# A change to a kernel

A Trainium2 kernel in raw Bass. Each change is traced through the code before it is run; then its result is given, and at the end why.

## The inputs

The reference program's inputs, by name, type and shape:

~~~text
L0_attn_x: float32 [8, 512, 256]
L0_attn_ln_w: float32 [2, 256]
L0_attn_ln_b: float32 [2, 256]
L0_attn_in_proj_w: float32 [2, 1160, 256]
L0_attn_conv_w: float32 [2, 640, 4]
L0_attn_conv_b: float32 [2, 640]
L0_attn_dt_bias: float32 [2, 8]
L0_attn_A_log: float32 [2, 8]
L0_attn_D: float32 [2, 8]
L0_attn_rms_w: float32 [2, 512]
L0_attn_out_proj_w: float32 [2, 256, 512]
L0_ffn_gate_w: float32 [256, 8]
L0_ffn_gate_b: float32 [8]
L0_ffn_w1: float32 [8, 256, 2048]
L0_ffn_b1: float32 [8, 2048]
L0_ffn_w2: float32 [8, 1024, 256]
L0_ffn_b2: float32 [8, 256]
~~~

## The kernel

This version passes the check below. Parts that the changes do not touch are left out, as marked.

~~~python
from contextlib import ExitStack
import concourse.bass as bass
from concourse import mybir
F32 = mybir.dt.float32
F16 = mybir.dt.float16
I32 = mybir.dt.int32
U32 = mybir.dt.uint32
ALU = mybir.AluOpType
ACT = mybir.ActivationFunctionType
AX = mybir.AxisListType
P = 128
NB, T, D = 8, 512, 256
# ... lines 13 to 22 left out
NE, FF = 8, 1024
NF = FF // P
NTOK = NB * T
NTILE = NTOK // P
W1N, W2N = KD * 2 * FF, NF * D
WEX = W1N + W2N
S1, S2 = 16.0, 32.0
SG = 1.0 / S1
# ... lines 31 to 33 left out
WB = 3
NJ = (2 * NTOK) // P + NE - 1
NJ += -NJ % WB
NJT = NJ + WB
LG = NK
CLEAR_STEPS = 10
CLEAR = (NJ - NTILE) // CLEAR_STEPS
assert CLEAR * CLEAR_STEPS == NJ - NTILE
# ... lines 42 to 50 left out
def at_least(eng, sem, count):
    if isinstance(count, int) and count <= 0:
        return
    eng.wait_ge(sem, count)
class Chain:
    def __init__(self, eng, sem, per, unit):
        self.eng, self.sem, self.base, self.per, self.n = eng, sem, per * unit, per, 0
# ... lines 58 to 63 left out
def quarter(n):
    a, b = n * WEX // 4, (n + 1) * WEX // 4
    cuts = [a, W1N, b] if a < W1N < b else [a, b]
    return [(u, v, S1 if v <= W1N else S2) for u, v in zip(cuts, cuts[1:])]
class Step:
    def __init__(self, u, half, layer, parity, fills, half_base, first=False, last=False, s3=False):
        self.u, self.h, self.layer, self.q = u, half, layer, parity
# ... lines 71 to 93 left out
def schedule(eng, body, prologue, epilogue):
    prologue(Step(-1, -1, 0, 1, FIRST, 0))
    body(Step(0, 0, 0, 0, PLAIN, 7, first=True))
    with eng.Fori(0, 3) as i:
# ... lines 98 to 102 left out
    with eng.Fori(0, 2) as i:
# ... lines 104 to 108 left out
def build(nc, x, w_in, conv_w, conv_b, ln_w, ln_b, dt_bias, a_log, d_skip, rms_w, w_out,
# ... lines 110 to 114 left out
    answer = nc.dram_tensor("answer", [NJ * P, D], F32, kind="Internal").ap()
    ctx = ExitStack()
    with ctx:
        def sb(name, shape, dt=F32):
            return ctx.enter_context(nc.sbuf_tensor(name, shape, dt))
        def sem(name):
            return ctx.enter_context(nc.semaphore(name))
# ... lines 122 to 132 left out
        jrow = sb("jrow", [P, NJT])
        jdum = sb("jdum", [P, NJT])
        jrow_i = sb("jrow_i", [P, NJT], I32)
        jdum_i = sb("jdum_i", [P, NJT], I32)
# ... lines 137 to 139 left out
        arena = sb("arena", [P, ARENA])
        def carver():
            at = [0]
            def carve(*shape, dt=F32, peek=False):
                n = 1
                for s in shape:
                    n *= s
                if dt is F16:
                    n //= 2
                ap = arena[:, at[0]:at[0] + n]
                assert at[0] + n <= ARENA, at[0] + n
                if not peek:
                    at[0] += n
                if dt is not F32:
                    ap = ap.bitcast(dt)
                if len(shape) == 2:
                    ap = ap.rearrange("p (a b) -> p a b", a=shape[0])
                elif len(shape) == 3:
                    ap = ap.rearrange("p (a b c) -> p a b c", a=shape[0], b=shape[1])
                elif len(shape) == 4:
                    ap = ap.rearrange("p (a b c d) -> p a b c d", a=shape[0], b=shape[1], c=shape[2])
                return ap
            return carve
        carve = carver()
# ... lines 164 to 191 left out
        wout_raw.append(carve(NCT, D, peek=True))
# ... lines 193 to 206 left out
        g = carve(2, NH, HD)
        ob = carve(2, NK, D)
        x1b = carve(2, NK, D)
        carve = carver()
        w_raw = carve(WEX)
        w_split = carve(2, 2, WEX, dt=F16)
        b1a, b1v = carve(NE, 2 * NF), carve(NE, NF)
        b2a = carve(NE, D)
# ... lines 215 to 221 stand in the diff
        behind, shift = carve(NTILE, NE - 1), carve(NTILE)
        rows_u = carve(NTILE, 2)
        nt, end = carve(NE), carve(NE)
        tcmp = carve(NE, NTILE)
        j128 = carve(NTILE)
        cmp_, cmp_nt = carve(NJT, NE), carve(NJT, NE)
        ej, stj, usedj, tmpj = carve(NJT), carve(NJT), carve(NJT), carve(NJT)
        plan_f = carve(3 * NJT + 2 * NE + WB)
        plan_i = carve(3 * NJT + 2 * NE + WB, dt=I32)
# ... lines 231 to 242 left out
        pa = [ctx.enter_context(nc.psum_tensor(f"pa{i}", [P, T], F32)) for i in range(2)]
        pe_ = [ctx.enter_context(nc.psum_tensor(f"pe{i}", [P, T], F32)) for i in range(2)]
        pt = ctx.enter_context(nc.psum_tensor("pt", [P, T], F32))
        pm = ctx.enter_context(nc.psum_tensor("pm", [P, T], F32))
        py = ctx.enter_context(nc.psum_tensor("py", [P, T], F32))
        pz = ctx.enter_context(nc.psum_tensor("pz", [P, T], F32))
        CBT, BTR, CS = pm[:, 0:P], pm[:, P:P + DS], pm[:, P + DS:P + DS + 3 * NH]
        OUT = pm[:, T - D:T]
# ... lines 251 to 293 left out
        scattered = [sem("scattered0"), sem("scattered1")]
        c_dve1, c_dve2, c_dve3 = sem("c_dve1"), sem("c_dve2"), sem("c_dve3")
        c_act, c_prep, c_pool = sem("c_act"), sem("c_prep"), sem("c_pool")
        hop = sem("hop")
        plan_done = sem("plan_done")
        padded = sem("padded")
        w_raw_in = sem("w_raw_in")
        w_have = sem("w_have")
# ... lines 302 to 308 stand in the diff
        late_w = sem("late_w")
        xq_in = [sem(f"xq_in{i}") for i in range(WB)]
        f_t_full, f_t_free = sem("f_t_full"), sem("f_t_free")
        f_full = [sem(f"f_full{i}") for i in range(4)]
        silu_done = [sem("silu_done0"), sem("silu_done1")]
        act_done = sem("act_done")
        o_full, o_ready = sem("o_full"), sem("o_ready")
        ans_out = [sem(f"ans_out{i}") for i in range(WB)]
        c_plan = sem("c_plan")
        idx_ready = sem("idx_ready")
        x1_back = sem("x1_back")
        low_sum = sem("low_sum")
        got = [sem("got0"), sem("got1")]
        f_sum, f_var, f_rs, f_out = sem("f_sum"), sem("f_var"), sem("f_rs"), sem("f_out")
        f_scale = sem("f_scale")
        cleared = sem("cleared")
        low_rows = sem("low_rows")
        low_got = sem("low_got")
        out_done = [sem("out_done0"), sem("out_done1")]
# ... lines 328 to 334 stand in the diff
            return ap.unsqueeze(2).to_broadcast([ap.shape[0], NH, HD])
        block = ctx.enter_context(nc.Block())
        @block.sync
        def _(sp):
            def turned(v):
                if v == 0:
                    return 1, 1
                return 0, 1 + 6 * v if v <= 10 else 69 + 8 * (v - 11)
            def load_hln(w):
                q = w % 2
                if w >= 2:
                    bank, fills = turned(w - 2)
                    sp.wait_ge(a_full[bank], fills)
                if w < NB:
                    sp.dma_start(hln[:, q], rows(x, w)).then_inc(hln_in[q], 16)
                else:
                    b = min(w - NB, NB - 1)
                    sp.wait_ge(stored[b % 2], 16 * (b // 2 + 1) + 16)
                    sp.dma_start(hln[:, q], rows(h1, b)).then_inc(hln_in[q], 16)
            load_hln(0)
            n_params = [0]
            def param(dst, src):
                sp.dma_start(dst, src).then_inc(params, 16)
# ... lines 358 to 376 left out
            sp.wait_ge(consts, N_CONSTS)
            for s in range(2):
                row = DUMMY + (2 + s) * P
                sp.dma_start(queue[row:row + P, :], zeros[:, :]).then_inc(stored[s], 16)
            for u in range(MAMBA_UNITS + 1):
                q = u % 2
                if u < MAMBA_UNITS:
                    at_least(sp, h_ready, u - 1)
                    if u >= 2:
                        sp.wait_ge(hx_out[q], 16 * (min(u - 2, NB - 2 + q) // 2 + 1))
                    sp.dma_start(hres[:, q], rows(x, u) if u < NB else rows(hx, u - NB)).then_inc(hres_in[q], 16)
                if 1 <= u <= NB:
                    sp.wait_ge(h_ready, u)
                    sp.dma_start(rows(h1, u - 1), ob[:, 1 - q]).then_inc(stored[1 - q], 16)
                    sp.wait_ge(hx_ready, u)
                    sp.dma_start(rows(hx, u - 1), hres[:, 1 - q]).then_inc(hx_out[1 - q], 16)
                if 2 <= u < 2 + CLEAR_STEPS:
                    a, b = NTILE + (u - 2) * CLEAR, NTILE + (u - 1) * CLEAR
                    sp.dma_start(answer[a * P:b * P, :].rearrange("(j p) d -> p j d", p=P),
                                 zeros[:, :].unsqueeze(1).to_broadcast([P, CLEAR, D])).then_inc(cleared, 16)
                if u > NB:
                    b = u - 1 - NB
                    sp.wait_ge(x1_ready, b + 1)
                    sp.dma_start(x1_rows[b * T:(b + 1) * T, :].rearrange("(k p) d -> p k d", p=P),
# ... lines 401 to 403 left out
            sp.wait_ge(plan_done, 1)
            for e in range(NE):
                end_e = sp.value_load(plan_i[0:1, 3 * NJT + e:3 * NJT + e + 1], min_val=0, max_val=NTOK)
                sp.dma_start(queue[bass.ds(end_e + e * QROWS, P), :], zeros[:, :]).then_inc(padded, 16)
            sp.wait_ge(padded, 16 * NE)
            for s in range(2):
                sp.wait_ge(scattered[s], 16 * 2 * NK * (NB // 2) + 16)
                sp.wait_ge(stored[s], 16 * NB + 16)
            def load_rows(i, r):
                row = sp.value_load(plan_i[0:1, bass.ds(WB * i + r, 1)], min_val=0, max_val=DUMMY + (WB - 1) * P)
                sp.dma_start(xq[:, r % WB], queue[bass.ds(row, P), :]).then_inc(xq_in[r % WB], 16)
            sp.wait_ge(cleared, 16 * CLEAR_STEPS)
            for r in range(WB):
                load_rows(0, r)
            sp.dma_start(b1a, b1).then_inc(bias_in, 16)
# ... lines 419 to 428 stand in the diff
                sp.dma_start(out[bass.ds((2 * i + q) * T, T), :].rearrange("(k p) d -> p k d", p=P),
                             fin[:, q]).then_inc(out_done[q], 16)
            with sp.Fori(0, NB // 2) as i:
                for q in range(2):
                    store_out(i, q)
            for q in range(2):
                sp.wait_ge(out_done[q], 16 * (NB // 2))
        @block.tensor
        def _(pe):
            def fill(st, name, product):
                bank, before = st.fill(name)
                at_least(pe, a_free[bank], before)
                product(pa[bank]).then_inc(a_full[bank], 1)
# ... lines 442 to 481 left out
            def s3_fill(st, name):
# ... lines 483 to 491 left out
                elif name == "lg":
                    for n in ("t0", "t1"):
                        bank, before = st.fill(n)
                        pe.wait_ge(a_free[bank], before + 1)
# ... lines 496 to 514 left out
            def chunk_a(c):
# ... lines 516 to 520 left out
                at_least(pe, pt_free, c.use("a"))
# ... lines 522 to 524 left out
                at_least(pe, pm_free, c.use("a"))
# ... lines 526 to 530 left out
                for h in range(2):
                    at_least(pe, e_free, 2 * n - 1 + h)
                    pe.matmul(pe_[h][:, :], tri_gt[:, :],
                              tri_a[:, c.kq, 4 * h:4 * h + 4, :].rearrange("p h t -> p (h t)"),
                              start=True, stop=True).then_inc(seg_full, 1)
            def chunk_z(c):
                pe.wait_ge(z_free, c.u6 + 2 * c.k - 1)
                pe.matmul(pz[:, :], cT[0:DS, c.q, c.k * P:(c.k + 1) * P],
                          state[0:DS, (c.k - 1) % 2].rearrange("p h d -> p (h d)"),
                          start=True, stop=True).then_inc(z_full, 1)
            def chunk_b(c):
# ... lines 542 to 544 left out
                at_least(pe, y_free, n)
# ... lines 546 to 548 left out
                if k < NK - 1:
                    pe.wait_ge(xw_ready, 3 * c.u + k + 1)
                    at_least(pe, z_free, u6 + 2 * k)
                    pe.wait_ge(pm_read, n + 1)
                    pe.matmul(pz[0:DS, :], bs[:, kq, :], xw[:, kq].rearrange("p h d -> p (h d)"),
# ... lines 554 to 598 left out
                do_fills(st, ["ln0", "ln1"] * s1)
                chunk_d(c[3])
                do_fills(st, ["z3"] * s1)
            def prologue(st):
                do_fills(st, FIRST[:-1])
                chunk_a(Chunk(st, NK))
                do_fills(st, FIRST[-1:])
            pe.wait_ge(consts, N_CONSTS)
# ... lines 607 to 637 stand in the diff
                            for n, (hl, x, d) in enumerate(passes):
                                ins = pe.matmul(bank[:, f * P:(f + 1) * P], w_split[:, p, hl, d * 2 * FF + col:d * 2 * FF + col + P],
                                                x[:, r, d, :], start=(n == 0), stop=(n == len(passes) - 1))
                        ins.then_inc(f_full[full], 1)
            def result(i, r, p):
                b = r % WB
                pe.wait_ge(o_ready, WB * i + (r + 1))
                for half in range(2):
                    pe.wait_ge(act_done, 2 * (WB * i + r) + half + 1)
                    passes = [(hl, a, f) for f in range(4 * half, 4 * half + 4) for hl, a in ((0, acth), (0, actl), (1, acth))]
                    for n, (hl, a, f) in enumerate(passes):
                        ins = pe.matmul(py[:, 0:D], a[:, b, f, :], part(p, hl, W1N + f * D, D),
                                        start=(half == 0 and n == 0), stop=(half == 1 and n == len(passes) - 1))
                ins.then_inc(o_full, 1)
# ... lines 652 to 684 stand in the diff
            def wait_fill(st, name):
                bank, before = st.fill(name)
                e.wait_ge(a_full[bank], before + 1)
                return bank, before
            def ln_out(st, name):
                bank, _ = wait_fill(st, name)
                d, ahead = int(name[2]), not (st.u == -1 and len(name) == 3) if isinstance(st.u, int) else True
                w, wq = (st.u + 2, st.q) if ahead else (0, 0)
                e.sem_inc(hop, 1)
                for dst in (uT[:, wq, 0, d, :], uf[:, d, :]):
                    ins = e.activation(dst, pa[bank][:, :], ACT.Identity,
                                       scale=lnw[:, bass.ds(w, 1), d], bias=lnb[:, bass.ds(w, 1), d])
                ins.then_inc(a_free[bank], 1)
            def spread(st, k):
                q, m = (st.q + k // NK) % 2, 4 * st.u + k
                at_least(e, seg_full, 2 * (m - 1))
                if k == NK:
                    e.wait_ge(a_ready, st.u + 2)
                for h in range(NH):
                    ins = e.activation(tri_a[:, k % 2, h], tri_le[:, :], ACT.Copy, scale=a_s[:, q, k % NK, h:h + 1])
                ins.then_inc(tri_ready, 1)
            def conv_first(st, c):
                idx = CONV_ORDER.index(c)
                l, m, mq = st.next_layer, 5 * (st.u + 1) + idx, (1 - st.q + idx) % 2
                bank, _ = wait_fill(st, c)
                at_least(e, xc_done, m - 1)
                ct = int(c[1])
                e.activation(acc[:, mq], pa[bank][:, :], ACT.Identity, scale=cw[:, l, ct, TAPS - 1:TAPS],
                             bias=cb[:, l, ct:ct + 1]).then_inc(acc_init, 1)
            def conv_tanh(st, c):
                idx = CONV_ORDER.index(c)
                mq = (1 - st.q + idx) % 2
                bank, before = st.fill(c)
                e.wait_ge(a_free[bank], before + 1)
                e.activation(th[:, mq], acc[:, mq], ACT.Tanh).then_inc(tanh_ready, 1)
            def z_tanh(st, k):
                bank, _ = wait_fill(st, f"z{k}")
                if k >= 2:
                    b2_, before = st.fill(f"z{k - 2}")
                    e.wait_ge(a_free[b2_], before + 1)
                e.activation(zt[:, k % 2], pa[bank][:, :], ACT.Tanh, scale=0.5 / S1).then_inc(zt_ready, 1)
            def softplus(st):
# ... lines 727 to 730 left out
                e.activation(l1, e1, ACT.Ln, bias=1.0).then_inc(sp_ln, 1)
            def chunk_a(c):
                n, kq = c.n, c.kq
                e.wait_ge(pt_full, c.use("a") + 1)
                at_least(e, xd_ready, n - 1)
                e.activation(xs[:, kq].rearrange("p h d -> p (h d)"), pt[:, :], ACT.Copy).then_inc(pt_free, 1)
                e.wait_ge(pm_full, c.use("a") + 1)
                e.activation(ex[:, kq].rearrange("p s h -> p (s h)"), CS, ACT.Exp)
                e.activation(bs[:, kq], BTR, ACT.Copy).then_inc(pm_read, 1)
                at_least(e, m_done, n - 1)
                for h in range(2):
                    e.wait_ge(seg_full, 2 * n + h + 1)
                    e.activation(decay[:, kq, 4 * h:4 * h + 4].rearrange("p h t -> p (h t)"), pe_[h][:, :],
                                 ACT.Exp).then_inc(e_free, 1)
            def chunk_c(c):
                q, n, kq = c.q, c.n, c.kq
                e.wait_ge(pt_full, c.use("o") + 1)
                e.activation(gT[:, kq, 0].rearrange("p c t -> p (c t)"), pt[:, :], ACT.Copy, scale=SG).then_inc(gh_ready, 1)
                e.wait_ge(g_ready, n + 1)
                at_least(e, ss_ready, n)
                e.activation(junk, g[:, kq].rearrange("p h d -> p (h d)"), ACT.Square,
                             accum_out=ss[:, q, c.k:c.k + 1]).then_inc(ss_ready, 1)
            def chunk_d(c):
# ... lines 754 to 756 left out
                e.activation(ob[:, c.q, c.k, :], OUT, ACT.Copy, scale=1.0 / S2).then_inc(pm_free, 1)
            def x1_out(st, d):
                bank, _ = wait_fill(st, f"t{d}")
                e.activation(x1T[:, d, :], pa[bank][:, :], ACT.Copy).then_inc(a_free[bank], 1)
# ... lines 761 to 763 left out
            def high_parts(n):
                if n == 0:
                    e.wait_ge(w_raw_in, 64)
                for a, b, scale in quarter(n):
                    ins = e.activation(w_split[:, 0, 0, a:b], w_raw[:, a:b], ACT.Copy, scale=scale)
# ... lines 769 to 850 left out
            e.wait_ge(params, 16 * N_PARAMS)
            e.activation(aneg, aneg, ACT.Exp).then_inc(c_prep, 1)
            def high_weights(l):
                e.activation(win[:, l, 0], win_raw[:, l], ACT.Copy, scale=S1).then_inc(high_w, 1)
                e.wait_ge(c_prep, 3 + l)
                e.activation(wout[:, l, 0], wout_raw[l], ACT.Copy).then_inc(high_w, 1)
            high_weights(0)
# ... lines 858 to 880 stand in the diff
            for r in range(WB):
                tile(0, r)
            with e.Fori(1, NJ // WB) as i:
                for r in range(WB):
                    tile(i, r)
            def normalise(i, first):
                for q in range(2):
# ... lines 888 to 892 left out
                    e.sem_inc(hop, 1)
                    for k in range(LG):
                        ins = e.activation(fin[:, q, k], fsum[:, q, k], ACT.Identity, scale=frs[:, q, k:k + 1],
                                           bias=fnb[:, q, k:k + 1])
                    ins.then_inc(f_out, 1)
            normalise(0, True)
            with e.Fori(1, NB // 2) as i:
                normalise(i, False)
        @block.vector
        def _(dve):
            def ln_stats(w, hw, wq):
# ... lines 904 to 908 left out
                dve.sem_inc(hop, 1)
# ... lines 910 to 914 left out
            def ln_apply(w, wq):
                dve.wait_ge(ln_rs, w + 1)
                for k in range(NK):
                    ins = dve.tensor_scalar(hln[:, wq, k, :], hln[:, wq, k, :], mv[:, k, 0:1], rs[:, k:k + 1],
                                            ALU.subtract, ALU.mult)
                ins.then_inc(ln_done, 1)
            def wait_fill(st, name):
                bank, before = st.fill(name)
                dve.wait_ge(a_full[bank], before + 1)
                return bank, before
            def u_low(w, wq, d, bank, fills):
                dve.wait_ge(a_free[bank], fills)
                dve.tensor_tensor(uT[:, wq, 1, d, :], uf[:, d, :], uT[:, wq, 0, d, :], ALU.subtract).then_inc(ul_ready, 1)
            def u_lows(st):
                for d in range(KD):
                    bank, before = st.fill(f"ln{d}")
                    u_low(st.u + 2, st.q, d, bank, before + 1)
            def g_low(c):
                dve.wait_ge(gh_ready, c.n + 1)
                dve.scalar_tensor_tensor(gT[:, c.kq, 1].rearrange("p c t -> p (c t)"), pt[:, :], SG,
                                         gT[:, c.kq, 0].rearrange("p c t -> p (c t)"), ALU.mult,
                                         ALU.subtract).then_inc(pt_free, 1)
            def dt_first(st):
                l, v = st.next_layer, st.u + 1
                bank, _ = wait_fill(st, "dt")
                src = pa[bank][:, 0:NK * NH].rearrange("p (k h) -> p k h", k=NK)
                ins = dve.scalar_tensor_tensor(dtr, src, 1.0 / S1, dtb[:, l].unsqueeze(1).to_broadcast([P, NK, NH]),
# ... lines 942 to 951 left out
            def taps(st, c, ch):
                idx, ct, l = CONV_ORDER.index(c), int(c[1]), st.next_layer
                m, mq = 5 * (st.u + 1) + idx, (1 - st.q + idx) % 2
                bank, _ = st.fill(c)
                dve.wait_ge(acc_init, m + 1)
                for s in range(1, TAPS):
                    ins = dve.scalar_tensor_tensor(acc[:, mq, s:T], pa[bank][:, 0:T - s],
# ... lines 959 to 973 left out
            def z_gate(st, k):
                vq = 1 - st.q
                bank, _ = st.fill(f"z{k}")
                dve.wait_ge(zt_ready, 4 * (st.u + 1) + k + 1)
                dve.scalar_tensor_tensor(zs[:, vq, k, :], zt[:, k % 2], 1.0, pa[bank][:, :], ALU.add,
                                         ALU.mult).then_inc(a_free[bank], 1)
            def end_a(st):
                dve.wait_ge(ss_ready, 4 * st.u)
                dve.tensor_scalar(sve, ss[:, 1 - st.q], 1.0 / (4 * S1 * S1 * DI), EPS, ALU.mult, ALU.add).then_inc(sve_ready, 1)
# ... lines 983 to 998 left out
            def chunk_mix(c):
# ... lines 1000 to 1002 left out
                at_least(dve, y_full, n - 1)
                dve.tensor_tensor(mix[:, kq], decay[:, kq], cbm[:, kq].unsqueeze(1).to_broadcast([P, NH, P]),
                                  ALU.mult).then_inc(m_done, 1)
            def chunk_b1(c):
                if c.k > 0:
                    dve.wait_ge(z_full, c.u6 + 2 * c.k)
                    dve.tensor_tensor(y1[:, c.kq], pz.rearrange("p (h d) -> p h d", h=NH), over_p(ex[:, c.kq, 0]),
                                      ALU.mult).then_inc(z_free, 1)
            def chunk_b2(c):
                n, k, kq = c.n, c.k, c.kq
                dve.wait_ge(y_full, n + 1)
                at_least(dve, g_ready, n - 1)
# ... lines 1015 to 1022 left out
                if k < NK - 1:
                    dve.wait_ge(z_full, c.u6 + 2 * k + 1)
                    new = pz[0:DS].rearrange("p (h d) -> p h d", h=NH)
# ... lines 1026 to 1030 left out
            def s3_stats(st):
# ... lines 1032 to 1037 left out
                dve.sem_inc(hop, 1)
# ... lines 1039 to 1043 left out
            def s3_apply(st):
                wq = 1 - st.q
                dve.wait_ge(r_rs, st.u - NB)
                before = st.h - 1 if wq == 1 else st.h
                dve.wait_ge(stored[wq], 16 * before + 16)
                dve.wait_ge(scattered[wq], 128 * (before - 4) + 16)
                for k in range(NK):
                    ins = dve.tensor_scalar(x1b[:, wq, k, :], ob[:, wq, k, :], rmv[:, k, 0:1], rrs[:, k:k + 1],
                                            ALU.subtract, ALU.mult)
                ins.then_inc(x1_ready, 1)
            def s3_top(st, ch):
                bank, before = wait_fill(st, "lg")
                src = pa[bank][:, 0:NK * NE].rearrange("p (k e) -> p k e", k=NK)
                dve.tensor_tensor(logit, src, gb.unsqueeze(1).to_broadcast([P, NK, NE]), ALU.add).then_inc(a_free[bank], 1)
                dve.wait_ge(a_free[bank], before + 1)
                dve.sem_inc(hop, 1)
# ... lines 1060 to 1062 left out
                dve.sem_inc(hop, 1)
# ... lines 1064 to 1066 left out
                dve.tensor_tensor(gap, top8[:, :, 1], top8[:, :, 0], ALU.subtract).then_inc(gap_ready, 1)
# ... lines 1068 to 1072 left out
            def s3_place(st, ch):
                bank, before = wait_fill(st, "rk")
                wq = 1 - st.q
                rank = pa[bank][:, 0:NK * NE].rearrange("p (k e) -> p k e", k=NK)
                total = pa[bank][:, NK * NE:2 * NK * NE].rearrange("p (k e) -> p k e", k=NK)
# ... lines 1078 to 1085 left out
                dve.wait_ge(a_free[bank], before + 1)
# ... lines 1087 to 1096 left out
                dve.tensor_copy(route[:, bass.ds(NK * (st.u - (NB + 1)), NK), :], pw)
# ... lines 1098 to 1174 left out
            def low_parts(n):
                dve.wait_ge(high0, n + 1)
                for a, b, scale in quarter(n):
                    ins = dve.scalar_tensor_tensor(w_split[:, 0, 1, a:b], w_raw[:, a:b], scale, w_split[:, 0, 0, a:b],
                                                   ALU.mult, ALU.subtract)
                if n == 3:
                    ins.then_inc(w_have, 1)
            def prologue(st):
                ch1 = Chain(dve, c_dve2, S1_LINKS, 0)
                for d in range(KD):
                    bank, before = st.fill(f"ln{d}")
                    u_low(0, 0, d, bank, before + 1)
# ... lines 1187 to 1199 left out
                for d in range(KD):
                    bank, before = st.fill(f"ln{d}n")
                    u_low(1, 1, d, bank, before + 1)
# ... lines 1203 to 1220 left out
            dve.tensor_scalar(cw, cw, 0.5 / S1, None, ALU.mult)
            dve.tensor_scalar(cb, cb, 0.5, None, ALU.mult)
            dve.tensor_scalar(rmsw, rmsw, S2 / (2 * S1 * SG), None, ALU.mult).then_inc(c_prep, 1)
# ... lines 1224 to 1229 left out
            def low_weights(l, done):
                dve.wait_ge(high_w, 2 * l + 1)
                dve.scalar_tensor_tensor(win[:, l, 1], win_raw[:, l], S1, win[:, l, 0], ALU.mult, ALU.subtract)
                dve.wait_ge(high_w, 2 * l + 2)
                dve.tensor_tensor(wout[:, l, 1], wout_raw[l], wout[:, l, 0], ALU.subtract).then_inc(done, 1)
# ... lines 1235 to 1238 left out
            def step(ins):
                at[0] += 1
                ins.then_inc(c_plan, 1)
                dve.wait_ge(c_plan, at[0])
            def cells(ap, n=NJT):
                return ap.unsqueeze(2).to_broadcast([1, n, NE])
            jr, jd = jrow[0:1, :], jdum[0:1, :]
            row_f, e_f = plan_f[0:1, 0:NJT], plan_f[0:1, NJT:2 * NJT]
# ... lines 1247 to 1253 stand in the diff
            step(dve.tensor_copy(end[0:1, 0:1], nt[0:1, 0:1]))
            for e in range(1, NE):
                step(dve.tensor_tensor(end[0:1, e:e + 1], end[0:1, e - 1:e], nt[0:1, e:e + 1], ALU.add))
            step(dve.tensor_tensor(cmp_[0:1], cells(jr), end[0:1].unsqueeze(1).to_broadcast([1, NJT, NE]), ALU.is_ge))
            dve.tensor_reduce(e_f, cmp_[0:1, :, 0:NE - 1], AX.X, ALU.add)
            dve.tensor_scalar(usedj[0:1], cmp_[0:1, :, NE - 1], -1.0, 1.0, ALU.mult, ALU.add)
            step(dve.tensor_tensor(cmp_nt[0:1], cmp_[0:1], nt[0:1].unsqueeze(1).to_broadcast([1, NJT, NE]), ALU.mult))
            dve.tensor_reduce(stj[0:1], cmp_nt[0:1], AX.X, ALU.add)
# ... lines 1262 to 1272 stand in the diff
            step(dve.scalar_tensor_tensor(tmpj[0:1], e_f, float(QROWS), tmpj[0:1], ALU.mult, ALU.add))
            step(dve.tensor_tensor(tmpj[0:1], tmpj[0:1], jd, ALU.subtract))
            step(dve.tensor_tensor(tmpj[0:1], tmpj[0:1], usedj[0:1], ALU.mult))
            dve.tensor_copy(plan_f[0:1, 3 * NJT + NE:3 * NJT + 2 * NE], end[0:1, :])
            step(dve.tensor_tensor(usedj[0:1, 0:NJ], jrow[0:1, 0:NJ], end[0:1, NE - 2:NE - 1].to_broadcast([1, NJ]),
                                   ALU.is_lt))
            dve.tensor_reduce(plan_f[0:1, 3 * NJT + 2 * NE:], usedj[0:1, 0:NJ].rearrange("p (g r) -> p r g", r=WB),
                              AX.X, ALU.add)
            step(dve.tensor_tensor(row_f, tmpj[0:1], jd, ALU.add))
            dve.tensor_copy(plan_i[0:1, :], plan_f[0:1, :]).then_inc(plan_done, 1)
            step(dve.tensor_scalar(moved, nt[:, 0:NE - 1], float(P), -float(QROWS), ALU.mult, ALU.add))
            for s in range(2):
                step(dve.tensor_tensor(behind, route[:, :, 2 + s].unsqueeze(2).to_broadcast([P, NTILE, NE - 1]),
                                       qbase[:, 1:NE].unsqueeze(1).to_broadcast([P, NTILE, NE - 1]), ALU.is_ge))
                step(dve.tensor_tensor(behind, behind, moved.unsqueeze(1).to_broadcast([P, NTILE, NE - 1]), ALU.mult))
                step(dve.tensor_reduce(shift, behind, AX.X, ALU.add))
                step(dve.tensor_tensor(rows_u[:, :, s], route[:, :, 2 + s], shift, ALU.add))
# ... lines 1290 to 1293 left out
            step(dve.tensor_tensor(rows_lh[:, 1], row1, row2, ALU.max))
            dve.tensor_copy(slot_low, rows_lh[:, 0]).then_inc(low_rows, 1)
            for s, (first, second) in enumerate(((keep, swap), (swap, keep))):
                dve.tensor_tensor(w_part, first, route[:, :, 0], ALU.mult)
                step(dve.tensor_tensor(w_lh[:, :, s], second, route[:, :, 1], ALU.mult))
                step(dve.tensor_tensor(w_lh[:, :, s], w_lh[:, :, s], w_part, ALU.add))
            dve.sem_inc(low_rows, 1)
            dve.sem_inc(o_ready, 1)
            def rows_low(i, r):
# ... lines 1303 to 1327 stand in the diff
                dve.wait_ge(o_full, WB * i + (r + 1))
                if not first:
                    dve.wait_ge(ans_out[b], 16 * i)
                dve.sem_inc(hop, 1)
                dve.scalar_tensor_tensor(yt[:, b], py[:, 0:D], 1.0 / (S1 * S2),
                                         b2a[:, bass.ds(ex_, 1), :].rearrange("p o d -> p (o d)"),
# ... lines 1334 to 1357 stand in the diff
                dve.tensor_copy(slot_c[:, q], rows_lh[:, 1, bass.ds(LG * (2 * i + q), LG)]).then_inc(idx_ready, 1)
            def finish(i, q, ahead):
                ch = Chain(dve, c_fin, 4, 2 * i + q)
                ch.link(dve.tensor_copy(wv[:, q], w_lh[:, bass.ds(LG * (2 * i + q), LG), :]))
                dve.wait_ge(got[q], 16 * LG * (i + 1))
                dve.sem_inc(hop, 1)
                if ahead:
                    slots(i + 1, q)
                for k in range(LG):
                    low = got_low[:, bass.ds(LG * (2 * i + q) + k, 1), :].rearrange("p o d -> p (o d)")
# ... lines 1368 to 1374 left out
                dve.sem_inc(hop, 1)
# ... lines 1376 to 1389 left out
            with dve.Fori(1, NB // 2 - 1) as i:
# ... lines 1391 to 1395 left out
        def _(pool):
# ... lines 1397 to 1408 left out
            pool.iota(jrow_i[:, :], [[1, NJT]], base=0, channel_multiplier=0)
            next_(pool.iota(jdum_i[:, :], [[0, NJT // WB], [P, WB]], base=DUMMY, channel_multiplier=0))
# ... lines 1411 to 1414 left out
            pool.tensor_scalar(qbase[:, :], jrow[:, 0:NE], float(QROWS), 0.0, ALU.mult, ALU.add)
            pool.tensor_scalar(count[:, :], jrow[:, 0:NE], float(QROWS), 0.0, ALU.mult, ALU.add)
# ... lines 1417 to 1424 left out
            pool.sem_inc(consts, 1)
# ... lines 1426 to 1433 left out
            def split(e):
                p = e % 2
                for n in range(4):
                    for a, b, scale in quarter(n):
                        raw, high, low = w_raw[:, a:b], w_split[:, p, 0, a:b], w_split[:, p, 1, a:b]
                        pool.tensor_scalar(high, raw, scale, 0.0, ALU.mult, ALU.add)
                        next_(pool.tensor_scalar(raw, raw, scale, 0.0, ALU.mult, ALU.add))
                        ins = pool.tensor_tensor(low, raw, high, ALU.subtract)
                next_(ins)
                pool.sem_inc(w_have, 1)
# ... lines 1444 to 1456 left out
            def scatter(m, mq, first, end_):
                if first == 0:
                    pool.wait_ge(slot_ready, m + 1)
                    pool.sem_inc(hop, 1)
                for n in range(first, end_):
                    pool.indirect_dma_start(queue, bass.IndirectOffsetOnAxis(ap=slot[:, mq, n:n + 1], axis=0),
# ... lines 1463 to 1466 left out
            def operands(c):
                q, n, k, kq, u6 = c.q, c.n, c.k, c.kq, c.u6
                pool.wait_ge(pt_free, c.use("a") + 1)
                at_least(pool, y_full, n - 1)
                pool.tensor_tensor(dtx[:, kq], xs[:, kq], by_head(dt_s[:, q, k]), ALU.mult).then_inc(dtx_ready, 1)
                if k < NK - 1:
                    pool.wait_ge(wdt_ready, n + 1)
                    at_least(pool, z_full, (u6 + 1) if k == 2 else (u6 - 1 - 2 * k))
                    pool.tensor_tensor(xw[:, kq], xs[:, kq], by_head(wdt[:, kq]), ALU.mult).then_inc(xw_ready, 1)
                at_least(pool, y_free, n - 1)
# ... lines 1477 to 1485 left out
            def gated(c):
                n, k, kq = c.n, c.k, c.kq
                pool.wait_ge(y_free, n + 1)
                at_least(pool, ss_ready, n - 1)
                before = {0: -1, 1: 1, 2: 3, 3: 5}[k]
                if isinstance(c.u, int) and c.u == 0 and k < 2:
                    before = 0
                at_least(pool, pt_free, 8 * c.u + before if before or k >= 2 else 0)
                pool.tensor_tensor(g[:, kq], y2[:, kq], zs[:, c.q, k].rearrange("p (h d) -> p h d", h=NH),
                                   ALU.mult).then_inc(g_ready, 1)
            def body(st):
# ... lines 1497 to 1503 left out
                gated(c[0])
# ... lines 1505 to 1511 left out
                gated(c[1])
# ... lines 1513 to 1517 left out
                gated(c[2])
# ... lines 1519 to 1521 left out
                gated(c[3])
# ... lines 1523 to 1536 left out
            for e in range(1, NE):
# ... lines 1538 to 1545 left out
                if e >= 2:
                    end_e = pool.value_load(plan_i[0:1, 3 * NJT + NE + e - 2:3 * NJT + NE + e - 1], min_val=0, max_val=NJ)
                    pool.wait_ge(o_ready, end_e + 1)
                    pool.sem_inc(hop, 1)
# ... lines 1550 to 1552 left out
            for s in range(WB):
                at = 3 * NJT + 2 * NE + s
                tiles = pool.value_load(plan_i[0:1, at:at + 1], min_val=NTILE // WB, max_val=NJ // WB)
                pool.wait_ge(ans_out[s], 16 * tiles)
                pool.sem_inc(hop, 1)
# ... lines 1558 to 1560 left out
            for t in range(NTILE):
                pool.indirect_dma_start(got_low[:, t, :], None, answer,
                                        bass.IndirectOffsetOnAxis(ap=slot_low[:, t:t + 1], axis=0)
# ... lines 1564 to 1569 left out
            for s in range(WB):
                pool.wait_ge(ans_out[s], 16 * (NJ // WB))
            def gather(i, q, first):
# ... lines 1573 to 1575 left out
                pool.sem_inc(hop, 1)
                for k in range(LG):
                    pool.indirect_dma_start(got_high[:, q, k, :], None, answer,
                                            bass.IndirectOffsetOnAxis(ap=slot_c[:, q, k:k + 1], axis=0)
# ... lines 1580 to 1582 left out
            with pool.Fori(1, NB // 2) as i:
                for q in range(2):
                    gather(i, q, False)
def kernel(**inputs):
# ... lines 1587 to 1592 left out
    def columns(a, tiles):
        a = a.reshape((a.shape[0], tiles, P) + a.shape[2:])
        return _np.moveaxis(a, 2, 0)
    def by_partition(a, tiles):
        return a.reshape(NE, tiles, P, -1).transpose(0, 2, 1, 3).reshape(NE, P, -1)
    laid = {
# ... lines 1599 to 1611 left out
        "w_exp": _np.concatenate([by_partition(get("ffn_w1"), KD), by_partition(get("ffn_w2"), NF)], axis=2),
        "b1": get("ffn_b1").reshape(NE, 2 * NF, P).transpose(2, 0, 1),
# ... lines 1614 to 1625 left out
~~~

## The check

Each version is built for the chip and then run in the instruction-level simulator with its race detector on. The run must end, and the outputs must be finite and agree with the reference within bounds. A version can fail by a data race, a semaphore race, a deadlock, NaN or inf, wrong values, a read of memory that it has not written, or a refusal by the build. The simulator fills memory that was never written with NaN and refuses most reads of bytes that still belong to an earlier tile.

## Change 1, to the kernel above

~~~diff
--- before.py
+++ after.py
@@ -215,7 +215,6 @@
         xq = carve(WB, D)
         xh, xl = carve(WB, KD, P, dt=F16), carve(WB, KD, P, dt=F16)
         sg = carve(2, 4, P)
-        glu = carve(2, 4 * P)
         acth, actl = carve(WB, NF, P, dt=F16), carve(WB, NF, P, dt=F16)
         yt = carve(WB, D)
         cnt, moved = carve(NE), carve(NE - 1)
@@ -302,7 +301,9 @@
         bias_in = sem("bias_in")
         xh_ready, x_done = sem("xh_ready"), sem("x_done")
         high0 = sem("high0")
-        c_glu = sem("c_glu")
+        bias_ready = sem("bias_ready")
+        glu_done = [sem("glu_done0"), sem("glu_done1")]
+        hi_done = [sem("hi_done0"), sem("hi_done1")]
         high_w = sem("high_w")
         uf_ready, ul_ready = sem("uf_ready"), sem("ul_ready")
         gh_ready = sem("gh_ready")
@@ -328,7 +329,7 @@
         c_fin = sem("c_fin")
         N_PARAMS = 16
         N_CONSTS = 1
-        GATE, VALUE = [pe_[0], pe_[1]], [pa[0], pa[1]]
+        GATE, VALUE, GLU = [pe_[0], pe_[1]], [pa[0], pa[1]], [pm, pz]
         def rows(dram, b):
             return dram[b].rearrange("(k p) d -> p k d", p=P)
         def over_p(ap, k=None):
@@ -419,10 +420,12 @@
             sp.dma_start(b2a, b2.unsqueeze(0).to_broadcast([P, NE, D])).then_inc(bias_in, 16)
             with sp.Fori(0, NJ // WB) as i:
                 for r in range(WB):
+                    sp.wait_ge(f_t_full, WB * i + (r + 1))
+                    sp.sem_inc(hop, 1)
+                    load_rows(i + 1, r)
                     sp.wait_ge(o_ready, WB * i + (r + 2))
                     sp.sem_inc(hop, 1)
                     sp.dma_start(answer[bass.ds((WB * i + r) * P, P), :], yt[:, r]).then_inc(ans_out[r], 16)
-                    load_rows(i + 1, r)
             def store_out(i, q):
                 sp.wait_ge(f_out, 2 * i + (q + 1))
                 sp.sem_inc(hop, 1)
@@ -607,31 +610,30 @@
             schedule(pe, body, prologue, lambda st: do_fills(st, ONLY3))
             def part(p, hl, first, n):
                 return w_split[:, bass.ds(p, 1), hl, first:first + n].rearrange("p a b -> p (a b)")
-            def parities(i):
-                v = pe.value_load(plan_i[0:1, bass.ds(i + 2 * NJT, 1)], min_val=0, max_val=15)
-                return [v % 2, (v // 2) % 2, (v // 4) % 2, v // 8], v % 8
+            def experts(i):
+                v = pe.value_load(plan_i[0:1, bass.ds(i + 2 * NJT, 1)], min_val=0, max_val=1023)
+                return [v % 8, (v // 8) % 8, (v // 64) % 8], v // 512
             def turn(i, r):
                 b = r % WB
                 pe.wait_ge(xq_in[b], 16 * (i + (r // WB + 1)))
                 at_least(pe, x_done, WB * i + r)
+                pe.sem_inc(hop, 1)
                 for d in range(KD):
                     ins = pe.transpose(pt[:, d * P:(d + 1) * P], xq[:, b, d * P:(d + 1) * P], ident[:, :])
                 ins.then_inc(f_t_full, 1)
-            def hidden(i, r, p):
+            def hidden(i, r, ex_):
+                turn(i, r + 1)
+                pe.wait_ge(w_have, ex_ + 1)
+                pe.sem_inc(hop, 1)
+                with pe.If(ex_ % 2 < 1):
+                    products(i, r, 0)
+                with pe.Else():
+                    products(i, r, 1)
+            def products(i, r, p):
                 j = WB * i + r
-                pe.wait_ge(x_done, j + 1)
-                pe.sem_inc(hop, 1)
-                with pe.If(p < 1):
-                    products(j, r, 0)
-                with pe.Else():
-                    products(j, r, 1)
-            def products(j, r, p):
                 for half in range(2):
                     for bank, first, full in ((GATE[half], FF, 2 * half), (VALUE[half], 0, 2 * half + 1)):
-                        if full % 2 == 0:
-                            at_least(pe, silu_done[half], j)
-                        else:
-                            at_least(pe, act_done, 2 * j - 1 + half)
+                        at_least(pe, silu_done[half] if full % 2 == 0 else glu_done[half], j)
                         for f in range(4):
                             col = first + (4 * half + f) * P
                             passes = [(hl, x, d) for d in range(KD) for hl, x in ((0, xh), (0, xl), (1, xh))]
@@ -652,33 +654,21 @@
             turn(0, 0)
             pe.wait_ge(plan_done, 1)
             pe.sem_inc(hop, 1)
-            p, _ = parities(0)
+            ex_, _ = experts(0)
             for r in range(WB):
-                hidden(0, r, p[r])
-                turn(0, r + 1)
+                hidden(0, r, ex_[r])
                 if r > 0:
-                    result(0, r - 1, p[r - 1])
-            def tiles(i, p, buffer):
+                    result(0, r - 1, ex_[r - 1] % 2)
+            with pe.Fori(1, NJ // WB) as i:
+                ex_, before = experts(i)
                 for r in range(WB):
-                    if buffer is None:
-                        hidden(i, r, p[r])
+                    hidden(i, r, ex_[r])
+                    if r == 0:
+                        result(i - 1, WB - 1, before)
                     else:
-                        pe.wait_ge(x_done, WB * i + (r + 1))
-                        products(WB * i + r, r, buffer)
-                    turn(i, r + 1)
-                    result(i - 1 if r == 0 else i, (r - 1) % WB, p[(r - 1) % 4])
-            with pe.Fori(1, NJ // WB) as i:
-                p, three = parities(i)
-                with pe.If(three < 1):
-                    tiles(i, p, 0)
-                with pe.Else():
-                    with pe.If(three >= 7):
-                        tiles(i, p, 1)
-                    with pe.Else():
-                        tiles(i, p, None)
-                    pe.sem_inc(hop, 1)
-            p, _ = parities(NJ // WB)
-            result(NJ // WB - 1, WB - 1, p[3])
+                        result(i, r - 1, ex_[r - 1] % 2)
+            _, before = experts(NJ // WB)
+            result(NJ // WB - 1, WB - 1, before)
         @block.scalar
         def _(act_e):
             e = act_e
@@ -858,23 +848,29 @@
             e.wait_ge(prepared, 1)
             schedule(e, body, prologue, epilogue)
             def rows_out(i, r):
-                ex_ = e.value_load(plan_i[0:1, bass.ds(WB * i + (r + NJT), 1)], min_val=0, max_val=NE - 1)
-                e.wait_ge(w_have, ex_ + 1)
                 e.wait_ge(f_t_full, WB * i + (r + 1))
                 e.activation(xh[:, r % WB].rearrange("p d t -> p (d t)"), pt[:, 0:KD * P], ACT.Copy).then_inc(xh_ready, 1)
+            def gate(i, r, half, ex_):
+                j = WB * i + r
+                e.wait_ge(f_full[2 * half], j + 1)
+                at_least(e, glu_done[half], j)
+                e.sem_inc(hop, 1)
+                for f in range(4):
+                    ff = NF + 4 * half + f
+                    ins = e.activation(sg[:, half, f, :], GATE[half][:, f * P:(f + 1) * P], ACT.Silu,
+                                       bias=b1a[:, bass.ds(ex_, 1), ff], scale=1.0 / S1)
+                ins.then_inc(silu_done[half], 1)
+            def high_part(i, r, half):
+                e.wait_ge(glu_done[half], WB * i + (r + 1))
+                e.activation(acth[:, r, 4 * half:4 * half + 4].rearrange("p f t -> p (f t)"), GLU[half][:, :],
+                             ACT.Copy).then_inc(hi_done[half], 1)
             def tile(i, r):
-                j = WB * i + r
                 ex_ = e.value_load(plan_i[0:1, bass.ds(WB * i + (r + NJT), 1)], min_val=0, max_val=NE - 1)
-                for half in range(2):
-                    e.wait_ge(f_full[2 * half], j + 1)
-                    at_least(e, act_done, 2 * j - 1 + half)
-                    e.sem_inc(hop, 1)
-                    for f in range(4):
-                        ff = NF + 4 * half + f
-                        ins = e.activation(sg[:, half, f, :], GATE[half][:, f * P:(f + 1) * P], ACT.Silu,
-                                           bias=b1a[:, bass.ds(ex_, 1), ff], scale=1.0 / S1)
-                    ins.then_inc(silu_done[half], 1)
                 rows_out(i, r + 1)
+                gate(i, r, 0, ex_)
+                high_part(i, r, 0)
+                gate(i, r, 1, ex_)
+                high_part(i, r, 1)
             e.wait_ge(plan_done, 1)
             rows_out(0, 0)
             e.wait_ge(bias_in, 32)
@@ -1247,7 +1243,8 @@
             par_f, len_f = plan_f[0:1, 2 * NJT:3 * NJT], plan_f[0:1, 3 * NJT:3 * NJT + NE]
             step(dve.tensor_scalar(j128, jrow[:, 0:NTILE], float(P), None, ALU.mult))
             step(dve.tensor_tensor(cnt, count[:, :], qbase[:, :], ALU.subtract))
-            dve.tensor_copy(len_f, cnt[0:1, :])
+            step(dve.tensor_copy(len_f, cnt[0:1, :]))
+            step(dve.tensor_scalar(cnt, cnt, 1.0, None, ALU.max))
             step(dve.tensor_tensor(tcmp, cnt.unsqueeze(2).to_broadcast([P, NE, NTILE]),
                                    j128.unsqueeze(1).to_broadcast([P, NE, NTILE]), ALU.is_gt))
             step(dve.tensor_reduce(nt, tcmp, AX.X, ALU.add))
@@ -1262,11 +1259,12 @@
             step(dve.tensor_tensor(cmp_[0:1], cmp_[0:1], sign[0:1, :].unsqueeze(1).to_broadcast([1, NJT, NE]), ALU.mult))
             step(dve.tensor_reduce(ej[0:1], cmp_[0:1, :, 0:NE - 1], AX.X, ALU.add))
             NG = NJT // WB
-            par, packed = ej[0:1].rearrange("p (g r) -> p g r", r=WB), par_f[:, 0:NG]
-            step(dve.tensor_copy(packed, par[:, :, 0]))
+            number, odd = e_f.rearrange("p (g r) -> p g r", r=WB), ej[0:1].rearrange("p (g r) -> p g r", r=WB)
+            packed = par_f[:, 0:NG]
+            step(dve.tensor_copy(packed, number[:, :, 0]))
             for m in range(1, WB):
-                step(dve.scalar_tensor_tensor(packed, par[:, :, m], float(1 << m), packed, ALU.mult, ALU.add))
-            step(dve.scalar_tensor_tensor(packed[:, 1:NG], par[:, 0:NG - 1, WB - 1], float(1 << WB), packed[:, 1:NG],
+                step(dve.scalar_tensor_tensor(packed, number[:, :, m], float(NE ** m), packed, ALU.mult, ALU.add))
+            step(dve.scalar_tensor_tensor(packed[:, 1:NG], odd[:, 0:NG - 1, WB - 1], float(NE ** WB), packed[:, 1:NG],
                                           ALU.mult, ALU.add))
             step(dve.tensor_tensor(tmpj[0:1], jr, stj[0:1], ALU.subtract))
             step(dve.tensor_scalar(tmpj[0:1], tmpj[0:1], float(P), None, ALU.mult))
@@ -1303,25 +1301,28 @@
                 dve.wait_ge(xh_ready, WB * i + (r + 1))
                 dve.tensor_tensor(xl[:, r % WB].rearrange("p d t -> p (d t)"), pt[:, 0:KD * P],
                                   xh[:, r % WB].rearrange("p d t -> p (d t)"), ALU.subtract).then_inc(x_done, 1)
-            def gated(i, r):
+            def gated(i, r, half, ex_):
                 j = WB * i + r
+                dve.wait_ge(f_full[2 * half + 1], j + 1)
+                dve.wait_ge(silu_done[half], j + 1)
+                dve.sem_inc(hop, 1)
+                for f in range(4):
+                    ff = 4 * half + f
+                    ins = dve.scalar_tensor_tensor(GLU[half][:, f * P:(f + 1) * P], VALUE[half][:, f * P:(f + 1) * P],
+                                                   b1v[:, bass.ds(ex_, 1), ff], sg[:, half, f, :],
+                                                   ALU.add, ALU.mult)
+                ins.then_inc(glu_done[half], 1)
+            def low_part(i, r, half):
+                dve.wait_ge(hi_done[half], WB * i + (r + 1))
+                dve.tensor_tensor(actl[:, r, 4 * half:4 * half + 4].rearrange("p f t -> p (f t)"), GLU[half][:, :],
+                                  acth[:, r, 4 * half:4 * half + 4].rearrange("p f t -> p (f t)"),
+                                  ALU.subtract).then_inc(act_done, 1)
+            def tile(i, r):
+                rows_low(i, r + 1)
                 ex_ = dve.value_load(plan_i[0:1, bass.ds(WB * i + (r + NJT), 1)], min_val=0, max_val=NE - 1)
                 for half in range(2):
-                    dve.wait_ge(f_full[2 * half + 1], j + 1)
-                    dve.wait_ge(silu_done[half], j + 1)
-                    dve.sem_inc(hop, 1)
-                    for f in range(4):
-                        ff = 4 * half + f
-                        ins = dve.scalar_tensor_tensor(glu[:, half, f * P:(f + 1) * P], VALUE[half][:, f * P:(f + 1) * P],
-                                                       b1v[:, bass.ds(ex_, 1), ff], sg[:, half, f, :],
-                                                       ALU.add, ALU.mult)
-                    ins.then_inc(c_glu, 1)
-                    dve.wait_ge(c_glu, 4 * j + 2 * half + 2)
-                    high = acth[:, r, 4 * half:4 * half + 4].rearrange("p f t -> p (f t)")
-                    dve.tensor_copy(high, glu[:, half]).then_inc(c_glu, 1)
-                    dve.wait_ge(c_glu, 4 * j + 2 * half + 3)
-                    dve.tensor_tensor(actl[:, r, 4 * half:4 * half + 4].rearrange("p f t -> p (f t)"), glu[:, half],
-                                      high, ALU.subtract).then_inc(act_done, 1)
+                    gated(i, r, half, ex_)
+                    low_part(i, r, half)
             def result(i, r, first):
                 b = r % WB
                 ex_ = dve.value_load(plan_i[0:1, bass.ds(WB * i + (r + NJT), 1)], min_val=0, max_val=NE - 1)
@@ -1334,24 +1335,20 @@
                                          ALU.mult, ALU.add).then_inc(o_ready, 1)
             rows_low(0, 0)
             dve.wait_ge(bias_in, 32)
-            dve.tensor_scalar(b1v, b1a[:, :, 0:NF], S1, None, ALU.mult).then_inc(c_glu, 1)
-            dve.wait_ge(c_glu, 1)
+            dve.tensor_scalar(b1v, b1a[:, :, 0:NF], S1, None, ALU.mult).then_inc(bias_ready, 1)
+            dve.wait_ge(bias_ready, 1)
             for r in range(WB):
-                gated(0, r)
-                rows_low(0, r + 1)
+                tile(0, r)
                 if r > 0:
                     result(0, r - 1, True)
-            gated(1, 0)
-            rows_low(1, 1)
+            tile(1, 0)
             result(0, WB - 1, True)
             for r in range(1, WB):
-                gated(1, r)
-                rows_low(1, r + 1)
+                tile(1, r)
                 result(1, r - 1, False)
             with dve.Fori(2, NJ // WB) as i:
                 for r in range(WB):
-                    gated(i, r)
-                    rows_low(i, r + 1)
+                    tile(i, r)
                     result(i - 1 if r == 0 else i, (r - 1) % WB, False)
             result(NJ // WB - 1, WB - 1, False)
             def slots(i, q):
~~~

### Trace

1. The diff in order.
 - Carver: `glu` goes, so `acth`, `actl`, `yt`, `cnt` and later buffers move down 1024 words.
 - Semaphores: `c_glu` goes; `bias_ready`, `glu_done`, `hi_done` come. `GLU = [pm, pz]`.
 - SP: `load_rows(i + 1, r)` now follows `f_t_full` and precedes the answer store.
 - PE: `experts` unpacks base-8 numbers, `hidden` calls `turn(i, r + 1)` first and waits `w_have`, the `tiles` branches go.
 - ACT: the `w_have` wait goes; `gate` and `high_part` come.
 - DVE plan: `len_f` copied before `cnt` is clamped to 1; packing by `NE ** m`.
 - DVE tiles: `gated` writes PSUM, `low_part` reads it.

2. Space. The second carve gets shorter by 2·4·128 = 1024 fp32 words, so the `ARENA` assertion gets looser. In the new layout `acth` starts at word 23232, `yt` ends at 27072, and `cnt` follows. `acth`, `actl` and `yt` are written only downstream of an `xq` load, and SP issues that after `scattered` and `stored` for both parities. The plan buffers now lie over other phase-one words; the first carver's sizes and the lines before `step` are left out, so that overlap cannot be tested.

3. SP. At tile j it waits `f_t_full >= j + 1`, so the transposes of j have finished reading `xq[r]`, then loads tile j+3 there. First trip: `f_t_full >= 1`, load 3 into slot 0. Last trip (i=23, r=2): load 74, index below NJT = 75. `turn(i, 3)` waits `xq_in[0] >= 16*(i + 2)`, the count after that load. Each load on a slot is issued only once PE consumed the previous one, so no two fills mix on one semaphore.

4. Can SP starve PE? `turn(j+1)` needs load j+1, issued at SP trip j-2, behind the store of j-3, which needs `o_ready >= j - 1`, that is result j-3. PE issues that result after `hidden(j-2)`, and DVE after `tile(j-2)`. Both precede `hidden(j)`, which closes the suspicion.

5. `pt`, `xh`, `xl`. `turn(0, 1)` waits `x_done >= 1`; in general `turn(j+1)` waits `x_done >= j + 1`. That frees `pt` and also makes `xh`/`xl` of j ready for `products(j)`, replacing the removed wait in `hidden`. Slot (j+1)%3 of `xh` was last read by `products(j-2)`; the Trainium skill's TensorE page says matmuls complete in program order, so `f_t_full = j + 2` implies those reads ended. `xl` follows through `xh_ready`.

6. Gate and value banks. PE refills `GATE[half]` after `silu_done[half] >= j` and `VALUE[half]` after `glu_done[half] >= j`; these are the completions of the only readers for tile j-1. `sg[:, half]` is rewritten after `glu_done[half] >= j`. Tile 0 skips through `at_least`; tile 1 waits for 1; tile 71 waits for 71.

7. `GLU`. Eight tensors of 512 fp32 occupy the eight banks, so `pm` and `pz` are each one bank. DVE writes, ACT reads after `glu_done >= j + 1`, DVE reads after `hi_done >= j + 1`. Does DVE write `pm` for j+1 during ACT's read? `low_part(j, half)` has already waited for `hi_done`, and it precedes `gated(j+1, half)` on DVE. While ACT reads one half, DVE is held at that half's `low_part`. First use against the mamba phase: `gated(0,0,0)` follows `f_full[1]` from PE and `silu_done[0]` from ACT, each after that engine's `schedule`.

8. Operand rules. `gated` has one PSUM tensor input, with `sg` and `b1v` in SBUF, and writes fp32 to PSUM. `low_part` has one PSUM and one SBUF input. The PSUM page of the Trainium skill limits VectorE to one PSUM tensor input and requires 4-byte PSUM writes; both hold. GpSimd touches neither bank. Shapes are 512 against 4·128.

9. `acth` reuse. ACT writes slot r for tile j after `glu_done(j)`. DVE reached `gated(j)` only after `result(j-3)`, which waited `o_full >= j - 2`, so PE's reads of the slot are over. PE's `act_done >= 2j + half + 1` comes from `low_part`, which saw `hi_done`; both `acth` and `actl` are covered.

10. Per-tile cycle. PE: turn(j+1), products(j), result(j-1). ACT: rows_out(j+1), then both halves. DVE: rows_low(j+1), both halves, result(j-1). `turn(j+1)` needs rows_low(j), which starts DVE's tile j-1. PE's result(j-1) needs `o_ready >= j`, meaning DVE result(j-2), issued after tile j-1. No loop forms.

11. Weights. Pool refills for expert e >= 2 after `o_ready >= end[e-2] + 1`. If expert e-1 were empty, `hidden` of e's first tile would wait for `w_have`, while result of the last e-2 tile stands behind that `hidden`: a deadlock. The clamp `ALU.max` with 1 gives each expert a tile. With last tile L of e-2, PE then runs hidden(L+1) with e-1, result(L), hidden(L+2) with e. Closed by the clamp.

12. Does the clamp fit? NJ = 64+7 = 71, raised to 72. A nonzero expert adds at most (c+127)/128, an empty one 1 = (0+128)/128; the total stays under 72. `len_f` keeps the true length, copied under `step` before the clamp, so zeros fill rows 0..127 of an empty expert and its tile reads written data. `moved` and `end` both use the same clamped `nt`.

13. Packing. Maximum 7 + 56 + 448 + 512 = 1023, matching `max_val=1023`. `v // 512` is 0 or 1 and comes from `odd[g-1, 2]`, the buffer of the prior group's last tile. NG = 25, and `experts(24)` reads index 24. For trailing tiles e is 7 and `w_have >= 8` is reachable. `e_f` is reduced before later `step` waits and only read afterwards. PE's `w_have` wait directly guards `products`, so dropping ACT's wait loses no weight ordering. `bias_ready` has one producer and one wait for 1.

14. Weighing: no printed line breaks an order, a count or an operand rule. The riskiest new access is DVE's write of `GLU[half]` beside ACT's read, closed by `dve.wait_ge(hi_done[half], WB * i + (r + 1))`. The shifted plan buffers remain untested for lack of lines. The forecast is a pass.

Verdict before the run: it passes the check (chance of passing: 80 in 100).

### Result

The version passed the check. It also gave the right result on a Trainium2 chip.

## Why change 1 passed

A near version failed with a data race:

~~~text
RaceCondition: Single-core race (core 0)
WRITE(arena) without proper synchronization with prior op READ(arena) which is DVE instruction #1591, but this WRITE is only synchronized with DVE instructions through #1590.
Prior Instruction I-11661 : DVE TensorCopy wait:S[c_plan]>=2 out=[dt.float32@arena_set+29436:[[50400, 1], [1, 8]]] in=[dt.float32@arena_set+27072:[[50400, 1], [1, 8]]] 
[cut]
~~~

From that version to this one:

~~~diff
--- before.py
+++ after.py
@@ -1244,5 +1244,5 @@
             step(dve.tensor_scalar(j128, jrow[:, 0:NTILE], float(P), None, ALU.mult))
             step(dve.tensor_tensor(cnt, count[:, :], qbase[:, :], ALU.subtract))
-            dve.tensor_copy(len_f, cnt[0:1, :])
+            step(dve.tensor_copy(len_f, cnt[0:1, :]))
             step(dve.tensor_scalar(cnt, cnt, 1.0, None, ALU.max))
             step(dve.tensor_tensor(tcmp, cnt.unsqueeze(2).to_broadcast([P, NE, NTILE]),
~~~

The change clamps `cnt` in place with `step(dve.tensor_scalar(cnt, cnt, 1.0, None, ALU.max))`, right after `len_f` is copied out of it. This is the most breakable place: the copy reads the 8 words that the clamp overwrites. `step(dve.tensor_copy(len_f, cnt[0:1, :]))` keeps it right, since `step` increments `c_plan` on the copy's completion and makes DVE wait before the clamp.

The near version lacked that wrap. Its message names a DVE TensorCopy, waiting `c_plan>=2`, that reads 8 floats at arena word 27072, which recounts to `cnt`, and writes word 29436, which recounts to `len_f` (`plan_f` at 29211 plus 3·75). The unsynchronised write is cut off in the message; the only printed write of `cnt` after the copy is the clamp, and the message has the write synchronised with DVE only through #1590 while the copy is #1591.

The deciding rule comes from the message: the checker wants a wait even between a read and a later overwrite on the same DVE. The Trainium skill's VectorE page measures stale same-engine reads after writes; no chip run of the near version is shown, so whether it does harm there is open. In the old kernel the same unwrapped copy was safe, because the instruction after it, the `tcmp` compare, only reads `cnt`.

The trace in hindsight. The forecast was right. Step 12 decided it, with "copied under `step` before the clamp"; it used this for the value of `len_f` and did not spell out that the clamp overwrites what the copy reads. Step 14 named `hi_done` as the riskiest line instead. The layout in step 2, with `cnt` following word 27072, agrees with the address in the message, and the tile bound, 71 raised to 72, recounts. Step 2 left the overlap of the moved plan buffers with earlier buffers open, because those lines are left out; the pass raises no fault there, in the simulator or in the one chip run.

To carry over. When a change adds an in-place update of a buffer in raw Bass, check that each earlier read of it on the same VectorE, a plain copy included, is followed before the overwrite by a wait on its own increment or on that of a later VectorE compute instruction, or by an explicit drain. A copy that was safe unwaited while the buffer was only read afterwards may no longer be.
